# A change to a kernel

A Trainium2 kernel in Tile for eight cores. Each change is traced through the code before it is run; then its result is given, and at the end why.

## The inputs

From the reference program:

~~~python
kernel_name = 'mk_adj_resnorm_d1_adj_1024_871dae'
_drawn_inputs = setup_float32
def setup_float32(seed: int = 0):
    np.random.seed(seed)
    _w = jnp.asarray
    def _rec_inputs():
        import jax
        import jax.numpy as jnp
        _gk = jax.random.key(0)
        x = -0.0002928 + 1 * jax.random.normal(jax.random.fold_in(_gk, 1), (4096, 1024), jnp.float32)
        _a = jax.random.bernoulli(jax.random.fold_in(_gk, 2), 0.00195312, (4096, 4096))
        _af = _a.astype(jnp.float32)
        adj = _af
        return x, adj
    x, adj = _rec_inputs()
    def _L0_gnn_setup():
        import jax, jax.numpy as jnp
        import numpy as np
        N = 4096
        D_IN = 1024
        H = 16
        DH = D_IN // H
        ALPHA = 0.2
        MASK_VAL = -65500.0
        key = jax.random.key(0)
        ks = jax.random.split(key, 7)
        x = jax.random.normal(ks[0], (N, D_IN), dtype=jnp.float32)
        adj = jax.random.randint(ks[1], (N, N), 0, 2).astype(jnp.float32)
        s = 1.0 / np.sqrt(D_IN)
        W_seq = jax.random.normal(ks[2], (D_IN, D_IN), dtype=jnp.float32) * s
        a1 = jax.random.normal(ks[3], (DH,), dtype=jnp.float32) / np.sqrt(DH)
        a2 = jax.random.normal(ks[4], (DH,), dtype=jnp.float32) / np.sqrt(DH)
        W_out = jax.random.normal(ks[5], (D_IN, D_IN), dtype=jnp.float32) * s
        b_out = jax.random.normal(ks[6], (D_IN,), dtype=jnp.float32) * 0.01
        return {'x': x, 'adj': adj, 'W_seq': W_seq, 'a1': a1, 'a2': a2, 'W_out': W_out, 'b_out': b_out}
    _L0_gnn_all = _L0_gnn_setup()
    _L0_gnn_in = {k: v for k, v in _L0_gnn_all.items() if k in ('W_seq', 'a1', 'a2', 'W_out', 'b_out', )}
    del _L0_gnn_all
    return {
        "x": x,
        "adj": adj,
        "L0_gnn_W_seq": _L0_gnn_in["W_seq"],
        "L0_gnn_a1": _L0_gnn_in["a1"],
        "L0_gnn_a2": _L0_gnn_in["a2"],
        "L0_gnn_W_out": _L0_gnn_in["W_out"],
        "L0_gnn_b_out": _L0_gnn_in["b_out"],
    }
def setup_float32(seed=0):
    import zlib
    import numpy as np
    out = dict(_drawn_inputs(seed))
    spreads = {}
    factors = {'L0_gnn_b_out': 6.668}
    for name, (base, spread) in spreads.items():
        noise = np.random.default_rng([zlib.crc32(name.encode()), seed]).standard_normal(out[name].shape)
        drawn = base * np.exp(spread * noise) if base else spread * noise
        out[name] = jnp.asarray(drawn.astype(out[name].dtype))
    for name, factor in factors.items():
        out[name] = (out[name] * factor).astype(out[name].dtype)
    return out
def setup_inputs():
    return {k: jnp.asarray(v).astype(jnp.bfloat16) for k, v in setup_float32(0).items()}
~~~

## The kernel

This version passes the check below.

~~~python
from collections import deque
import concourse.bass as bass
from concourse import mybir
from concourse.masks import make_identity
from concourse.replica_groups import get_cc_xor_peer_info
ALU = mybir.AluOpType
ACTF = mybir.ActivationFunctionType
AX = mybir.AxisListType
BF = mybir.dt.bfloat16
F32 = mybir.dt.float32
F16 = mybir.dt.float16
U32 = mybir.dt.uint32
U16 = mybir.dt.uint16
N, D, H, DH = 4096, 1024, 16, 64
RT = 4
ET = 9
K = 32
F = D + 2 * H
ALPHA = 0.2
GROUPS = [list(range(8))]
def input_shard_spec():
    r = ("core_a", "core_b", "hbm")
    return {"x": (r, None), "adj": (r, None)}
def _rank0_route(arm):
    rank = arm.logical % 8
    peer = get_cc_xor_peer_info(arm.logical, rank, node_id_4=arm.node_id_4)
    route = dict(pid=peer.peer_pid, routing_id=peer.peer_routing_id, dma_engine_mask=peer.peer_dma_mask)
    return rank, route
def _arrivals_at_rank0():
    return sum(bin(get_cc_xor_peer_info(r, r, node_id_4=0).peer_dma_mask).count("1") for r in range(1, 8))
def kernel(tc, ins, outs):
    nc = tc.nc
    x, adj = ins["x"], ins["adj"]
    w_seq, w_out = ins["L0_gnn_W_seq"], ins["L0_gnn_W_out"]
    a1, a2, b_out = ins["L0_gnn_a1"], ins["L0_gnn_a2"], ins["L0_gnn_b_out"]
    out = outs[0]
    table = nc.dram_tensor("seq_table", [8, 512, F], U16)
    table_rows = table[:, :, :].flatten().rearrange("(a b) -> a b", b=F)
    lands = [nc.dram_tensor(f"land{t}", [8, 128, D], BF) for t in range(RT)]
    on0 = nc.sync.partition_id() == 0
    ET_ = mybir.EngineType
    ordered = {ET_.PE, ET_.Activation, ET_.DVE, ET_.Pool}
    with (
        tc.sbuf_pool(name="const", bufs=1) as cp,
        tc.sbuf_pool(name="work", bufs=1) as wp,
        tc.psum_pool(name="big", bufs=3) as pb,
        tc.psum_pool(name="small", bufs=2) as ps,
        tc.manual_schedule(engines=ordered),
    ):
        nc.scalar.preload_act_table_set("natural_log_exp_and_others")
        xt = [cp.tile([128, D], BF, name=f"x{t}") for t in range(RT)]
        wseq = wp.tile([128, 8, D], BF, name="wseq", tag="b16", bufs=2)
        WT = wp.tile([128, 8, 8, 128], BF, name="WT", tag="b16", bufs=2)
        ad = [wp.tile([128, N], BF, name=f"ad{t}", tag="b8", bufs=10) for t in range(RT)]
        wv = w_seq[:, :].rearrange("(k p) n -> p k n", p=128)
        def load_x(t):
            nc.sync.dma_start(out=xt[t][:], in_=x[t * 128:(t + 1) * 128, :])
        def load_adj(t):
            nc.sync.dma_start(out=ad[t][:], in_=adj[t * 128:(t + 1) * 128, :])
        acol = cp.tile([128, 2], BF, name="acol")
        load_adj(0)
        load_x(0)
        for q in range(4):
            nc.sync.dma_start(out=wseq[:, 2 * q:2 * q + 2, :], in_=wv[:, 2 * q:2 * q + 2, :])
            if q == 0:
                for i, av in enumerate((a1, a2)):
                    for hh in range(2):
                        nc.sync.dma_start(out=acol[hh * DH:(hh + 1) * DH, i:i + 1], in_=av[:].unsqueeze(1))
        for t in range(1, RT):
            load_x(t)
        for t in range(1, RT):
            load_adj(t)
        bo = cp.tile([2, D], BF, name="bo")
        nc.vector.memset(bo[:], 1.0)
        nc.scalar.dma_start(out=bo[0:1, :], in_=b_out[:].unsqueeze(0))
        ident = cp.tile([128, 128], BF, name="ident")
        make_identity(nc, ident[:])
        ablk = cp.tile([128, 2, 2], BF, name="ablk")
        nc.vector.memset(ablk[:], 0.0)
        seg_iota = cp.tile([128, 256], BF, name="seg_iota")
        nc.gpsimd.iota(seg_iota[:], [[1, 256]], base=1, channel_multiplier=0, allow_small_or_imprecise_dtypes=True)
        seg_base = cp.tile([128, 16, 8], F32, name="seg_base")
        nc.gpsimd.iota(seg_base[:], [[256, 16], [0, 8]], base=0, channel_multiplier=0, allow_small_or_imprecise_dtypes=True)
        upper = cp.tile([128, 128], BF, name="upper")
        nc.gpsimd.memset(upper[:], 1.0)
        nc.gpsimd.affine_select(out=upper[:], in_=upper[:], compare_op=ALU.is_gt, fill=0.0, base=0, pattern=[[1, 128]], channel_multiplier=-1)
        iota_e = cp.tile([128, ET * 128], F16, name="iota_e")
        nc.gpsimd.iota(iota_e[:], [[1, ET * 128]], base=0, channel_multiplier=0, allow_small_or_imprecise_dtypes=True)
        iota_k = cp.tile([128, K], F32, name="iota_k")
        nc.gpsimd.iota(iota_k[:], [[1, K]], base=0, channel_multiplier=0, allow_small_or_imprecise_dtypes=True)
        epos = cp.tile([128, ET], F32, name="epos")
        nc.gpsimd.iota(epos[:], [[128, ET]], base=0, channel_multiplier=1, allow_small_or_imprecise_dtypes=True)
        ones_r = cp.tile([2, 128], BF, name="ones_r")
        nc.vector.memset(ones_r[:], 1.0)
        ones32 = cp.tile([32, 128], F32, name="ones32")
        nc.vector.memset(ones32[:], 1.0)
        identf = cp.tile([128, 128], F32, name="identf")
        nc.vector.tensor_copy(identf[:], ident[:])
        V = cp.tile([128, RT, K + 1 + H], F32, name="V")
        mine = cp.tile([128, RT, F], U16, name="mine")
        s2v = mine[:, :, D:F].bitcast(F32)
        s2own = cp.tile([128, RT, H], F32, name="s2own")
        s2all = cp.tile([128, 8, RT, H], F32, name="s2all")
        wa = cp.tile([128, 8, 2, 8, 2], BF, name="wa")
        wout = wp.tile([128, 8, D], BF, name="wout", tag="b16", bufs=2)
        xT = [None] * RT
        def x_transpose(t):
            pt = ps.tile([128, 8, 128], BF, name="sm")
            for k in range(8):
                nc.tensor.transpose(pt[:, k, :], xt[t][:, k * 128:(k + 1) * 128], ident[:])
            xT[t] = wp.tile([128, 8, 128], BF, name=f"xT{t}")
            nc.scalar.copy(xT[t][:], pt[:])
        def fold_scores(fill):
            pwa = ps.tile([128, 8, 8, 2, 2], F32, name="sm")
            for g in range(4):
                pt = pb.tile([128, 2, 8, 128], BF, name="mm")
                for kk in range(2):
                    for c in range(8):
                        nc.tensor.transpose(pt[:, kk, c, :], wseq[:, 2 * g + kk, c * 128:(c + 1) * 128], ident[:])
                nc.scalar.copy(WT[:, 2 * g, :, :], pt[:, 0, :, :])
                nc.scalar.copy(WT[:, 2 * g + 1, :, :], pt[:, 1, :, :])
                if g:
                    fold_mm(pwa, g - 1)
            project_seq(0)
            fold_mm(pwa, 3)
            fill(4)
            for q in range(2):
                nc.vector.tensor_copy(wa[:, :, q, :, :], pwa[:, :, :, q, :])
        def fold_mm(pwa, g):
            for k in (2 * g, 2 * g + 1):
                for c in range(8):
                    nc.tensor.matmul(pwa[:, k, c, :, :].rearrange("p a b -> p (a b)"), WT[:, k, c, :], ablk[:].rearrange("p a b -> p (a b)"), start=True, stop=True)
        def project_seq(t):
            sq = pb.tile([128, D], F32, name="mm")
            for k in range(8):
                for hf in range(2):
                    nc.tensor.matmul(sq[:, hf * 512:(hf + 1) * 512], xT[t][:, k, :], wseq[:, k, hf * 512:(hf + 1) * 512], start=(k == 0), stop=(k == 7))
            dst = mine[:, t, 0:D].bitcast(BF)
            nc.scalar.copy(dst.rearrange("p (d h) -> p h d", h=H), sq[:].rearrange("p (h d) -> p h d", h=H))
        def project_scores(t):
            sp = ps.tile([128, 2, H], F32, name="sm")
            for k in range(8):
                nc.tensor.matmul(sp[:].rearrange("p a b -> p (a b)"), xT[t][:, k, :], wa[:, k, :, :, :].rearrange("p q c b -> p (q c b)"), start=(k == 0), stop=(k == 7))
            nc.scalar.copy(s2v[:, t, :], sp[:, 1, :])
            nc.scalar.copy(s2own[:, t, :], sp[:, 1, :])
            nc.scalar.copy(V[:, t, K + 1:], sp[:, 0, :])
        st = [dict() for _ in range(RT)]
        s1e = [cp.tile([128, ET, H], F32, name=f"s1e{t}") for t in range(RT)]
        jidx = [cp.tile([128, ET], U32, name=f"ji{t}") for t in range(RT)]
        onehot = [cp.tile([128, ET, 128], BF, name=f"oh{t}") for t in range(RT)]
        def encode(t, eng, lo=0, hi=16):
            e3 = ad[t][:].rearrange("p (s c) -> p s c", s=16)[:, lo:hi, :]
            eng.tensor_tensor(e3, e3, seg_iota[:].unsqueeze(1).to_broadcast([128, hi - lo, 256]), ALU.mult)
        def segment(t, s):
            if s == 0:
                st[t]["sl"] = wp.tile([128, 16, 8], F32, name="sl", bufs=2)
            nc.vector.max(st[t]["sl"][:, s, :], ad[t][:, s * 256:(s + 1) * 256])
        def slots(t):
            sl = st[t]["sl"]
            mk = wp.tile([128, 16, 8], F32, name="mk", bufs=2)
            deg = wp.tile([128, 1], F32, name="deg", bufs=2)
            degb = wp.tile([128, 1], BF, name="degb", bufs=2)
            half = wp.tile([128, 1], F32, name="half", bufs=2)
            nc.vector.tensor_scalar(mk[:], sl[:], 0.0, None, ALU.is_gt)
            yield 1
            nc.vector.tensor_reduce(deg[:], mk[:].rearrange("p a b -> p (a b)"), AX.X, ALU.add)
            nc.vector.tensor_tensor(mk[:], mk[:], seg_base[:], ALU.mult)
            nc.vector.tensor_copy(degb[:], deg[:])
            nc.vector.tensor_tensor(sl[:], sl[:], mk[:], ALU.add)
            nc.vector.tensor_scalar(half[:], deg[:], 0.5, -0.5, ALU.mult, ALU.add)
            st[t].update(degb=degb, half=half)
            yield 1
            cur = sl[:].rearrange("p a b -> p (a b)")
            for r in range(K // 8):
                nc.vector.max(V[:, t, 8 * r:8 * r + 8], cur)
                yield 1
                if r < K // 8 - 1:
                    nx = wp.tile([128, 128], F32, name="nx", bufs=4)
                    nc.vector.match_replace(nx[:], V[:, t, 8 * r:8 * r + 8], cur, 0.0)
                    cur = nx[:]
                    yield 1
        def ranges(t):
            half = st[t]["half"]
            po = ps.tile([128, 512], F32, name="sm")
            nc.tensor.matmul(po[:, 0:1], upper[:], st[t]["degb"][:], start=True, stop=True)
            yield 1
            nmid = wp.tile([128, 1], F32, name="nmid", bufs=2)
            nc.vector.scalar_tensor_tensor(nmid[:], po[:, 0:1], -1.0, half[:], ALU.mult, ALU.subtract)
            nc.vector.tensor_copy(V[:, t, K:K + 1], po[:, 0:1])
            dist = wp.tile([128, ET * 128], F16, name="dist", bufs=2)
            nc.scalar.activation(dist[:], iota_e[:], ACTF.Abs, bias=nmid[:])
            vh = wp.tile([128, 2, K + 1 + H], BF, name="vh", bufs=2)
            yield 1
            nc.vector.tensor_copy(vh[:, 0, :], V[:, t, :])
            yield 1
            nc.vector.tensor_tensor(vh[:, 1, :], V[:, t, :], vh[:, 0, :], ALU.subtract)
            yield 3
            OT = wp.tile([128, ET, 128], BF, name="OT", bufs=2)
            nc.vector.tensor_scalar(OT[:].rearrange("p a b -> p (a b)"), dist[:], half[:], None, ALU.is_le)
            st[t].update(OT=OT, vh=vh)
        def spread(t):
            OT, vh = st[t]["OT"], st[t]["vh"]
            ev = ps.tile([128, ET, K + 1 + H], F32, name="sm")
            for e in range(ET):
                for q in range(2):
                    nc.tensor.matmul(ev[:, e, :], OT[:, e, :], vh[:, q, :], start=(q == 0), stop=(q == 1))
            pt = pb.tile([128, 2048], BF, name="mm")
            for e in range(ET):
                nc.tensor.transpose(pt[:, e * 128:(e + 1) * 128], OT[:, e, :], ident[:])
            nc.scalar.copy(s1e[t][:], ev[:, :, K + 1:])
            nc.scalar.copy(onehot[t][:].rearrange("p a b -> p (a b)"), pt[:, 0:ET * 128])
            st[t]["ev"] = ev
            yield 5
        def pick(t):
            ev = st[t]["ev"]
            ke = wp.tile([128, ET], F32, name="ke", bufs=2)
            nc.vector.tensor_tensor(ke[:], epos[:], ev[:, :, K], ALU.subtract)
            yield 1
            sel = wp.tile([128, ET, K], F32, name="sel", bufs=2)
            nc.vector.tensor_tensor(sel[:], iota_k[:].unsqueeze(1).to_broadcast([128, ET, K]), ke[:].unsqueeze(2).to_broadcast([128, ET, K]), ALU.is_equal)
            yield 1
            nc.vector.tensor_tensor(sel[:], sel[:], ev[:, :, 0:K], ALU.mult)
            yield 1
            jf = wp.tile([128, ET], F32, name="jf", bufs=2)
            nc.vector.tensor_reduce(jf[:], sel[:], AX.X, ALU.add)
            yield 1
            nc.vector.tensor_scalar(jidx[t][:], jf[:], 1.0, 0.0, ALU.subtract, ALU.max)
        mbc = cp.tile([128, 2 * H], F32, name="mbc")
        def score_range():
            mm2 = wp.tile([128, 2, H], F32, name="mm2")
            s2r = s2all[:].rearrange("p r t h -> p h (r t)")
            nc.vector.tensor_reduce(mm2[:, 1, :], s2r, AX.X, ALU.min)
            nc.vector.tensor_reduce(mm2[:, 0, :], s2r, AX.X, ALU.max)
            nc.vector.tensor_scalar(mm2[:, 1, :], mm2[:, 1, :], -1.0, None, ALU.mult)
            pm = ps.tile([32, 128], F32, name="sm")
            nc.tensor.transpose(pm[:], mm2[:].rearrange("p a b -> p (a b)"), identf[:])
            yield 3
            mx = wp.tile([32, 1], F32, name="mx")
            nc.vector.tensor_reduce(mx[:], pm[:], AX.X, ALU.max)
            yield 1
            dg = wp.tile([32, 32], F32, name="dg")
            nc.vector.tensor_scalar(dg[:], identf[0:32, 0:32], mx[:], None, ALU.mult)
            pm2 = ps.tile([128, 32], F32, name="sm")
            nc.tensor.matmul(pm2[:], ones32[:], dg[:], start=True, stop=True)
            yield 3
            nc.vector.tensor_copy(mbc[:], pm2[:])
        CH = 3
        def gathers(t):
            gs = []
            for c in range(ET // CH):
                G = wp.tile([128, CH, F], U16, name="G", tag="b8", bufs=10)
                for q in range(CH):
                    e = CH * c + q
                    nc.gpsimd.indirect_dma_start(G[:, q, :], None, table_rows, bass.IndirectOffsetOnAxis(ap=jidx[t][:, e:e + 1], axis=0), bounds_check=N - 1, oob_is_err=False)
                gs.append(G)
            st[t]["gs"] = gs
        def weigh(t, parts=1):
            u = wp.tile([128, ET, H], F32, name="u", bufs=2)
            lm = wp.tile([128, ET, H], F32, name="lm", bufs=2)
            w = wp.tile([128, ET, H], BF, name="w", bufs=3)
            st[t]["w"] = w
            nc.vector.tensor_tensor(lm[:], s1e[t][:], mbc[:, 0:H].unsqueeze(1).to_broadcast([128, ET, H]), ALU.add)
            nc.vector.scalar_tensor_tensor(lm[:], lm[:], ALPHA, lm[:], ALU.mult, ALU.max)
            for p in range(parts):
                for c in range(p * 3 // parts, (p + 1) * 3 // parts):
                    cs = slice(CH * c, CH * c + CH)
                    nc.vector.tensor_tensor(u[:, cs, :], st[t]["gs"][c][:, :, D:F].bitcast(F32), s1e[t][:, cs, :], ALU.add)
                ps_ = slice(p * ET // parts, (p + 1) * ET // parts)
                yield 1
                nc.vector.scalar_tensor_tensor(u[:, ps_, :], u[:, ps_, :], ALPHA, u[:, ps_, :], ALU.mult, ALU.max)
                yield 1
                nc.vector.tensor_tensor(u[:, ps_, :], u[:, ps_, :], lm[:, ps_, :], ALU.subtract)
                nc.scalar.activation(w[:, ps_, :], u[:, ps_, :], ACTF.Exp)
                yield 2
        def attend(t, e):
            if e == 0:
                st[t]["acc"] = pb.tile([128, D], F32, name="mm")
                st[t]["den"] = ps.tile([128, H], F32, name="sm")
            acc, den, w, G = st[t]["acc"], st[t]["den"], st[t]["w"], st[t]["gs"][e // CH]
            q = e % CH
            gv = G[:, q, 0:D].bitcast(BF).rearrange("p (d h) -> p d h", h=H)
            nc.vector.tensor_tensor(gv, gv, w[:, e, :].unsqueeze(1).to_broadcast([128, DH, H]), ALU.mult)
            for hf in range(2):
                nc.tensor.matmul(acc[:, hf * 512:(hf + 1) * 512], onehot[t][:, e, :], G[:, q, hf * 512:(hf + 1) * 512].bitcast(BF), start=(e == 0), stop=(e == ET - 1))
            nc.tensor.matmul(den[:], onehot[t][:, e, :], w[:, e, :], start=(e == 0), stop=(e == ET - 1))
        def normalize(t):
            rd = wp.tile([128, H], F32, name="rd", bufs=2)
            nc.vector.tensor_scalar(rd[:], st[t]["den"][:], 1e-30, None, ALU.max)
            nc.vector.reciprocal(rd[:], rd[:])
            hid = wp.tile([128, D], BF, name="hid", bufs=2)
            nc.vector.tensor_tensor(hid[:].rearrange("p (h d) -> p d h", h=H), st[t]["acc"][:].rearrange("p (d h) -> p d h", h=H), rd[:].unsqueeze(1).to_broadcast([128, DH, H]), ALU.mult)
            pt = ps.tile([128, 8, 128], BF, name="sm")
            for k in range(8):
                nc.tensor.transpose(pt[:, k, :], hid[:, k * 128:(k + 1) * 128], ident[:])
            hT = wp.tile([128, 8, 128], BF, name="hT", bufs=2)
            nc.scalar.copy(hT[:], pt[:])
            st[t]["hT"] = hT
        def outproj(t, parts):
            hT = st[t]["hT"]
            po = pb.tile([128, D], F32, name="mm")
            neg = wp.tile([128, D], F32, name="neg")
            ex = wp.tile([128, D], BF, name="ex", bufs=2)
            for p in range(parts):
                for k in range(8):
                    for hf in range(2)[p * 2 // parts:(p + 1) * 2 // parts]:
                        nc.tensor.matmul(po[:, hf * 512:(hf + 1) * 512], hT[:, k, :], wout[:, k, hf * 512:(hf + 1) * 512], start=(k == 0), stop=False)
                for hf in range(2)[p * 2 // parts:(p + 1) * 2 // parts]:
                    nc.tensor.matmul(po[:, hf * 512:(hf + 1) * 512], ones_r[:], bo[:, hf * 512:(hf + 1) * 512], start=False, stop=True)
                sl = slice(p * D // parts, (p + 1) * D // parts)
                nc.scalar.activation(neg[:, sl], po[:, sl], ACTF.Relu, scale=-1.0, bias=1.0)
                nc.scalar.activation(ex[:, sl], neg[:, sl], ACTF.Exp, scale=-1.0)
            st[t].update(po=po, ex=ex)
        def residual(t, parts=1):
            po, ex = st[t]["po"], st[t]["ex"]
            y = wp.tile([128, D], BF, name="y", bufs=2)
            sm = wp.tile([128, 6], F32, name="sm6", bufs=2)
            for p in range(parts):
                sl = slice(p * D // parts, (p + 1) * D // parts)
                nc.vector.tensor_tensor(y[:, sl], po[:, sl], ex[:, sl], ALU.max)
                nc.vector.scalar_tensor_tensor(y[:, sl], y[:, sl], 1.0, xt[t][:, sl], ALU.mult, ALU.add, accum_out=sm[:, 4 + p:5 + p])
            if parts == 2:
                nc.vector.tensor_tensor(sm[:, 4:5], sm[:, 4:5], sm[:, 5:6], ALU.add)
            nc.vector.tensor_scalar(sm[:, 1:2], sm[:, 4:5], -1.0 / D, None, ALU.mult)
            nc.scalar.activation(ex[:], y[:], ACTF.Square, bias=sm[:, 1:2], accum_out=sm[:, 2:3])
            st[t].update(y=y, sm=sm)
        def variance(t):
            sm = st[t]["sm"]
            nc.vector.tensor_scalar(sm[:, 2:3], sm[:, 2:3], 1.0 / D, 1e-5, ALU.mult, ALU.add)
            nc.scalar.activation(sm[:, 2:3], sm[:, 2:3], ACTF.Ln)
            nc.scalar.activation(sm[:, 3:4], sm[:, 2:3], ACTF.Exp, scale=-0.5)
        def scale(t):
            y, sm = st[t]["y"], st[t]["sm"]
            o = wp.tile([128, D], BF, name="o", bufs=3)
            nc.vector.tensor_scalar(o[:], y[:], sm[:, 1:2], sm[:, 3:4], ALU.add, ALU.mult)
            st[t]["o"] = o
        with tc.collective(replica_groups=GROUPS, shared_outs=[table[:, :, :], s2all[:]], sems=RT + 1) as cc:
            def send(t):
                return cc.remote_dma_broadcast_einops(table[:, t * 128:(t + 1) * 128, :], mine[:, t, :], remote_sem=cc.sems[t], repeat="R p f -> S R p f")
            fillers = deque()
            def fill(n):
                for _ in range(n):
                    if fillers:
                        fillers.popleft()()
            def run(*stages):
                for stage in stages:
                    for n in stage:
                        fill(n)
            def queue_tile(t, enc):
                if enc:
                    for lo in range(0, 16, 4):
                        fillers.append(lambda lo=lo: encode(t, nc.vector, lo, lo + 4))
                for q in range(16):
                    fillers.append(lambda q=q: segment(t, q))
            def project(t):
                project_seq(t)
                project_scores(t)
            x_transpose(0)
            queue_tile(0, True)
            fill(4)
            for hh in range(2):
                nc.vector.tensor_copy(ablk[hh * DH:(hh + 1) * DH, :, hh], acol[hh * DH:(hh + 1) * DH, :])
            fill(99)
            run(slots(0))
            queue_tile(1, True)
            fold_scores(fill)
            project_scores(0)
            inc = send(0)
            for t in range(1, RT):
                x_transpose(t)
            project(1)
            send(1)
            encode(3, nc.gpsimd, 0, 4)
            encode(3, nc.gpsimd, 4, 8)
            project(2)
            send(2)
            encode(3, nc.gpsimd, 8, 12)
            project(3)
            inc2 = cc.remote_dma_broadcast_einops(s2all[:].rearrange("p r t h -> p r (t h)"), s2own[:].rearrange("p t h -> p (t h)"), remote_sem=cc.sems[RT], repeat="R p f -> S p R f")
            send(3)
            encode(3, nc.gpsimd, 12, 16)
            fill(99)
            queue_tile(2, True)
            run(slots(1))
            fill(99)
            queue_tile(3, False)
            run(ranges(0), spread(0), pick(0), slots(2), ranges(1))
            cc.wait_inc(cc.sems[RT], inc2, acquire=[s2all[:]])
            run(spread(1), pick(1))
            fill(99)
            rng = score_range()
            fillers.extend([lambda: next(rng, None)] * 4)
            run(slots(3))
            fill(99)
            fillers.append(lambda: None)
            for t in range(RT):
                cc.wait_inc(cc.sems[t], inc, acquire=[table[:, t * 128:(t + 1) * 128, :]])
        arrivals = _arrivals_at_rank0()
        out_v = out[:, :].rearrange("(r t p) f -> t r p f", t=RT, p=128)
        gathers(0)
        gathers(1)
        nc.gpsimd.dma_start(out=wout[:], in_=w_out[:, :].rearrange("(k p) n -> p k n", p=128))
        with tc.collective(replica_groups=GROUPS, shared_outs=[l[:, :, :] for l in lands], sems=RT) as cc:
            def ship(t):
                o = st[t]["o"]
                for arm in tc.SwitchCoreId([mybir.EngineType.Pool], n=128):
                    rank, route = _rank0_route(arm)
                    if rank:
                        cc.remote_dma(lands[t][rank, :, :], o[:], remote_sem=cc.sems[t], **route)
                    elif t == 0:
                        cc.wait_entry_barrier(synchronizes=[lands[t][:, :, :]])
                nc.sync.dma_start(out=out_v[t][0], in_=o[:], cond=on0, cond_hint=True)
            def store(t):
                for arm in tc.SwitchCoreId([mybir.EngineType.Pool], n=128):
                    if arm.logical % 8 == 0:
                        cc.wait_inc(cc.sems[t], arrivals, acquire=[lands[t][:, :, :]])
                nc.sync.dma_start(out=out_v[t][1:8], in_=lands[t][1:8, :, :], cond=on0, cond_hint=True)
            attends = deque(lambda e=e: attend(0, e) for e in range(ET))
            first = weigh(0, 3)
            next(first)
            def start_weigh():
                next(first, None)
            def start_attend():
                attends.popleft()()
            fillers.extend([start_weigh, start_weigh] + [start_weigh, start_attend, start_weigh, start_attend, start_weigh, start_attend] * 2 + [start_attend] * 3)
            run(ranges(2), spread(2), pick(2))
            gathers(2)
            run(ranges(3), spread(3), pick(3))
            gathers(3)
            fill(99)
            run(weigh(1))
            for e in range(2):
                attend(1, e)
            normalize(0)
            for e in range(2, ET):
                attend(1, e)
            run(weigh(2))
            outproj(0, 1)
            for t in range(1, RT + 1):
                def edges(lo, hi):
                    if t + 1 < RT:
                        for e in range(lo, hi):
                            attend(t + 1, e)
                edges(0, 2)
                if t < RT:
                    normalize(t)
                if t == RT - 1:
                    outproj(t - 1, 1)
                edges(2, 5)
                residual(t - 1, 2 if t == RT else 1)
                edges(5, 7)
                variance(t - 1)
                edges(7, 9)
                scale(t - 1)
                if t > 1:
                    store(t - 2)
                ship(t - 1)
                if t + 2 < RT:
                    run(weigh(t + 2))
                if t < RT and t != RT - 2:
                    outproj(t, 2 if t == RT - 1 else 1)
            store(RT - 1)
~~~

## The check

Each version is built for the chip and then run in the instruction-level simulator with its race detector on. The run must end, and the outputs must be finite and agree with the reference within bounds. A version can fail by a data race, a semaphore race, a deadlock, NaN or inf, wrong values, a read of memory that it has not written, or a refusal by the build. The simulator fills memory that was never written with NaN and refuses most reads of bytes that still belong to an earlier tile. Tile gives a tile its slot at its first write; tiles of one tag take their slots in the order in which the code first writes them, while other ready work may be reordered; a deadlock over slots is found when the kernel is built. The race detector takes semaphore waits and drains, with what follows from them, as order. Queue order serves between TensorE's matmuls and transposes, except in the row-tile case below; on another engine it does not order a compute instruction's write after an earlier compute instruction's read, whatever the distance. It also counts as data races, when nothing orders them, two engines on one PSUM bank and 32-partition quadrant, reads included; two matmuls from different row tiles of one tiling mode into one bank and quadrant; and two Pool instructions in which different Q7 cores both read or both write the same 16 partitions, the cores being counted from each operand's start partition. A wait on an engine's compute instruction covers its earlier compute instructions. Most reads of SBUF or PSUM bytes last written under another tensor's name are refused, padding included.

## Change 1, to the kernel above

~~~diff
--- before.py
+++ after.py
@@ -27,7 +27,7 @@
     route = dict(pid=peer.peer_pid, routing_id=peer.peer_routing_id, dma_engine_mask=peer.peer_dma_mask)
     return rank, route
 def _arrivals_at_rank0():
-    return sum(bin(get_cc_xor_peer_info(r, r, node_id_4=0).peer_dma_mask).count("1") for r in range(1, 8))
+    return [bin(get_cc_xor_peer_info(r, r, node_id_4=0).peer_dma_mask).count("1") for r in range(1, 8)]
 def kernel(tc, ins, outs):
     nc = tc.nc
     x, adj = ins["x"], ins["adj"]
@@ -158,9 +158,9 @@
         def slots(t):
             sl = st[t]["sl"]
             mk = wp.tile([128, 16, 8], F32, name="mk", bufs=2)
-            deg = wp.tile([128, 1], F32, name="deg", bufs=2)
-            degb = wp.tile([128, 1], BF, name="degb", bufs=2)
-            half = wp.tile([128, 1], F32, name="half", bufs=2)
+            deg = wp.tile([128, 1], F32, name="deg", bufs=4)
+            degb = wp.tile([128, 1], BF, name="degb", bufs=4)
+            half = wp.tile([128, 1], F32, name="half", bufs=4)
             nc.vector.tensor_scalar(mk[:], sl[:], 0.0, None, ALU.is_gt)
             yield 1
             nc.vector.tensor_reduce(deg[:], mk[:].rearrange("p a b -> p (a b)"), AX.X, ALU.add)
@@ -184,7 +184,7 @@
             po = ps.tile([128, 512], F32, name="sm")
             nc.tensor.matmul(po[:, 0:1], upper[:], st[t]["degb"][:], start=True, stop=True)
             yield 1
-            nmid = wp.tile([128, 1], F32, name="nmid", bufs=2)
+            nmid = wp.tile([128, 1], F32, name="nmid", bufs=4)
             nc.vector.scalar_tensor_tensor(nmid[:], po[:, 0:1], -1.0, half[:], ALU.mult, ALU.subtract)
             nc.vector.tensor_copy(V[:, t, K:K + 1], po[:, 0:1])
             dist = wp.tile([128, ET * 128], F16, name="dist", bufs=2)
@@ -297,26 +297,29 @@
             st[t]["hT"] = hT
         def outproj(t, parts):
             hT = st[t]["hT"]
-            po = pb.tile([128, D], F32, name="mm")
             neg = wp.tile([128, D], F32, name="neg")
             ex = wp.tile([128, D], BF, name="ex", bufs=2)
+            n = D // parts
+            pos = []
             for p in range(parts):
+                po = pb.tile([128, n], F32, name="mm")
+                pos.append(po)
                 for k in range(8):
-                    for hf in range(2)[p * 2 // parts:(p + 1) * 2 // parts]:
-                        nc.tensor.matmul(po[:, hf * 512:(hf + 1) * 512], hT[:, k, :], wout[:, k, hf * 512:(hf + 1) * 512], start=(k == 0), stop=False)
-                for hf in range(2)[p * 2 // parts:(p + 1) * 2 // parts]:
-                    nc.tensor.matmul(po[:, hf * 512:(hf + 1) * 512], ones_r[:], bo[:, hf * 512:(hf + 1) * 512], start=False, stop=True)
-                sl = slice(p * D // parts, (p + 1) * D // parts)
-                nc.scalar.activation(neg[:, sl], po[:, sl], ACTF.Relu, scale=-1.0, bias=1.0)
+                    for q in range(0, n, 512):
+                        nc.tensor.matmul(po[:, q:q + 512], hT[:, k, :], wout[:, k, p * n + q:p * n + q + 512], start=(k == 0), stop=False)
+                for q in range(0, n, 512):
+                    nc.tensor.matmul(po[:, q:q + 512], ones_r[:], bo[:, p * n + q:p * n + q + 512], start=False, stop=True)
+                sl = slice(p * n, (p + 1) * n)
+                nc.scalar.activation(neg[:, sl], po[:], ACTF.Relu, scale=-1.0, bias=1.0)
                 nc.scalar.activation(ex[:, sl], neg[:, sl], ACTF.Exp, scale=-1.0)
-            st[t].update(po=po, ex=ex)
+            st[t].update(po=pos, ex=ex)
         def residual(t, parts=1):
             po, ex = st[t]["po"], st[t]["ex"]
             y = wp.tile([128, D], BF, name="y", bufs=2)
             sm = wp.tile([128, 6], F32, name="sm6", bufs=2)
             for p in range(parts):
                 sl = slice(p * D // parts, (p + 1) * D // parts)
-                nc.vector.tensor_tensor(y[:, sl], po[:, sl], ex[:, sl], ALU.max)
+                nc.vector.tensor_tensor(y[:, sl], po[p][:], ex[:, sl], ALU.max)
                 nc.vector.scalar_tensor_tensor(y[:, sl], y[:, sl], 1.0, xt[t][:, sl], ALU.mult, ALU.add, accum_out=sm[:, 4 + p:5 + p])
             if parts == 2:
                 nc.vector.tensor_tensor(sm[:, 4:5], sm[:, 4:5], sm[:, 5:6], ALU.add)
@@ -345,9 +348,18 @@
                 for stage in stages:
                     for n in stage:
                         fill(n)
+            def merge(*stages):
+                live = list(stages)
+                while live:
+                    for stage in list(live):
+                        n = next(stage, None)
+                        if n is None:
+                            live.remove(stage)
+                        else:
+                            yield n - 1
             def queue_tile(t, enc):
                 if enc:
-                    for lo in range(0, 16, 4):
+                    for lo in range(8 if t == 3 else 0, 16, 4):
                         fillers.append(lambda lo=lo: encode(t, nc.vector, lo, lo + 4))
                 for q in range(16):
                     fillers.append(lambda q=q: segment(t, q))
@@ -365,33 +377,30 @@
             fold_scores(fill)
             project_scores(0)
             inc = send(0)
+            encode(3, nc.gpsimd, 0, 8)
             for t in range(1, RT):
                 x_transpose(t)
             project(1)
             send(1)
-            encode(3, nc.gpsimd, 0, 4)
-            encode(3, nc.gpsimd, 4, 8)
             project(2)
             send(2)
-            encode(3, nc.gpsimd, 8, 12)
             project(3)
             inc2 = cc.remote_dma_broadcast_einops(s2all[:].rearrange("p r t h -> p r (t h)"), s2own[:].rearrange("p t h -> p (t h)"), remote_sem=cc.sems[RT], repeat="R p f -> S p R f")
             send(3)
-            encode(3, nc.gpsimd, 12, 16)
             fill(99)
             queue_tile(2, True)
             run(slots(1))
             fill(99)
-            queue_tile(3, False)
-            run(ranges(0), spread(0), pick(0), slots(2), ranges(1))
+            queue_tile(3, True)
+            run(slots(2), ranges(0), spread(0), pick(0))
+            run(ranges(1), spread(1), pick(1))
+            fill(99)
             cc.wait_inc(cc.sems[RT], inc2, acquire=[s2all[:]])
-            run(spread(1), pick(1))
-            fill(99)
             rng = score_range()
             fillers.extend([lambda: next(rng, None)] * 4)
             run(slots(3))
             fill(99)
-            fillers.append(lambda: None)
+            run(merge(ranges(2), ranges(3)), spread(2), merge(pick(2), spread(3)), pick(3))
             for t in range(RT):
                 cc.wait_inc(cc.sems[t], inc, acquire=[table[:, t * 128:(t + 1) * 128, :]])
         arrivals = _arrivals_at_rank0()
@@ -399,34 +408,34 @@
         gathers(0)
         gathers(1)
         nc.gpsimd.dma_start(out=wout[:], in_=w_out[:, :].rearrange("(k p) n -> p k n", p=128))
-        with tc.collective(replica_groups=GROUPS, shared_outs=[l[:, :, :] for l in lands], sems=RT) as cc:
+        with tc.collective(replica_groups=GROUPS, shared_outs=[l[:, :, :] for l in lands], sems=RT + 6) as cc:
             def ship(t):
                 o = st[t]["o"]
                 for arm in tc.SwitchCoreId([mybir.EngineType.Pool], n=128):
                     rank, route = _rank0_route(arm)
                     if rank:
-                        cc.remote_dma(lands[t][rank, :, :], o[:], remote_sem=cc.sems[t], **route)
+                        cc.remote_dma(lands[t][rank, :, :], o[:], remote_sem=cc.sems[t + rank - 1 if t == RT - 1 else t], **route)
                     elif t == 0:
                         cc.wait_entry_barrier(synchronizes=[lands[t][:, :, :]])
                 nc.sync.dma_start(out=out_v[t][0], in_=o[:], cond=on0, cond_hint=True)
             def store(t):
-                for arm in tc.SwitchCoreId([mybir.EngineType.Pool], n=128):
-                    if arm.logical % 8 == 0:
-                        cc.wait_inc(cc.sems[t], arrivals, acquire=[lands[t][:, :, :]])
-                nc.sync.dma_start(out=out_v[t][1:8], in_=lands[t][1:8, :, :], cond=on0, cond_hint=True)
+                if t < RT - 1:
+                    for arm in tc.SwitchCoreId([mybir.EngineType.Pool], n=128):
+                        if arm.logical % 8 == 0:
+                            cc.wait_inc(cc.sems[t], sum(arrivals), acquire=[lands[t][:, :, :]])
+                    nc.sync.dma_start(out=out_v[t][1:8], in_=lands[t][1:8, :, :], cond=on0, cond_hint=True)
+                else:
+                    for r in range(1, 8):
+                        for arm in tc.SwitchCoreId([mybir.EngineType.Pool], n=128):
+                            if arm.logical % 8 == 0:
+                                cc.wait_inc(cc.sems[t + r - 1], arrivals[r - 1], acquire=[lands[t][r, :, :]])
+                        nc.sync.dma_start(out=out_v[t][r], in_=lands[t][r, :, :], cond=on0, cond_hint=True)
             attends = deque(lambda e=e: attend(0, e) for e in range(ET))
-            first = weigh(0, 3)
-            next(first)
-            def start_weigh():
-                next(first, None)
-            def start_attend():
+            run(weigh(0, 3))
+            while attends:
                 attends.popleft()()
-            fillers.extend([start_weigh, start_weigh] + [start_weigh, start_attend, start_weigh, start_attend, start_weigh, start_attend] * 2 + [start_attend] * 3)
-            run(ranges(2), spread(2), pick(2))
             gathers(2)
-            run(ranges(3), spread(3), pick(3))
             gathers(3)
-            fill(99)
             run(weigh(1))
             for e in range(2):
                 attend(1, e)
~~~

### Trace

1. Hunks in order.
 - `_arrivals_at_rank0` returns a list of seven mask popcounts instead of their sum.
 - `deg`, `degb`, `half`, `nmid`: tags go from 2 to 4 slots.
 - `outproj`/`residual`: one `[128, D]` tile `po` becomes `parts` tiles of `[128, n]`, tag `mm`, kept in the list `pos`.
 - New generator `merge`; `queue_tile` encodes from segment 8 when t is 3.
 - `encode(3, nc.gpsimd, 0, 8)` moves behind `send(0)`; the other Pool encodes go.
 - `slots(2)` moves ahead of `ranges(0)`; the s2all wait moves behind `pick(1)`; `ranges`, `spread` and `pick` of tiles 2 and 3 move into the first collective.
 - Second collective: 10 semaphores. The last tile ships on `cc.sems[t + rank - 1]` and is stored per rank.
 - All nine attends of tile 0 now precede `gathers(2)` and `gathers(3)`.

2. Do 10 semaphores cover the indices? With t=3 and ranks 1 to 7, `t + rank - 1` gives 3 to 9. `sems=RT + 6` gives 0 to 9. Tiles 0 to 2 use 0 to 2, so no semaphore serves two tiles.

3. Can a wait be met by a foreign increment? Sender r at t=3 signals only semaphore 2+r. Rank 0 waits on `cc.sems[t + r - 1]` for `arrivals[r - 1]`: r=1 semaphore 3 entry 0, r=4 semaphore 6 entry 3, r=7 semaphore 9 entry 6. Each has one sender and one shipment. The earlier tiles still wait for `sum(arrivals)`. The list entry is the popcount of the mask that the same sender puts in `dma_engine_mask`, and the old total was the sum of these. How `remote_dma` counts internally is not printed, but a per-sender count is what that sum was made of.

4. Does the store read only acquired rows? `out_v[t][r]` reads `lands[t][r, :, :]` after `acquire=[lands[t][r, :, :]]`, for r=1 to 7. Row 0 is written by no rank and read by none; rank 0 sends `o` directly. `out_v[t]` is r p f, so `out_v[t][r]` is [128, 1024], matching the land row. Whether the collective demands that row 0 of the last land be acquired is not in the printed lines.

5. Can the split `po` run short of PSUM? An `mm` slot is 4 KiB, two banks, from `[128, D]` F32 or `[128, 2048]` BF; three slots make six banks, and `sm` makes two, eight in all. Only `outproj(3, 2)` has two pieces. The `mm` order from the attends is acc0, acc1, po0, acc2, po1, acc3, po2, po3a, po3b. In program order `normalize(3)` reads acc3 and `residual(2)` reads po2 before `outproj(3, 2)` writes. Three slots suffice.

6. Are the piece indices right? Parts 2 gives n=512: p=0 uses `wout` columns 0 to 511, p=1 columns 512 to 1023, `bo` likewise, and `ex[:, sl]` matches. Parts 1 gives n=1024 with q=0 and 512 as before. `residual(t - 1, 2 if t == RT else 1)` uses 2 only for tile 3, so `po[0]` and `po[1]` exist exactly where used. Each 512-column F32 output is one bank. ACT reads `po[p]` and DVE reads it afterwards, since DVE needs `ex`, which comes from `neg`. No two engines meet in that bank.

7. Does `merge` skip or reorder work? Each live stage is advanced once per round until exhausted; it yields n-1, at least 0, so `fill(0)` is harmless. For `merge(ranges(2), ranges(3))`: po2 and its matmul, po3 and its matmul, then nmid2 with the V copy and dist2, nmid3 and dist3, vh2, vh3, then both low halves, then OT2, OT3. The tags `dist`, `vh` and `OT` have two slots and both are free after `spread(1)`.

8. Does `sm` deadlock with two slots? Order: po0, ev0, po1, ev1, pm, pm2, po2, po3, ev2, ev3, den0. The readers of po2 and po3 precede ev2. `spread(2)` writes ev2; `merge(pick(2), spread(3))` takes ev3 into the other slot, while pick(2) still reads ev2. Nothing needs a third slot until den0, which comes after `pick(3)`. `spread(3)` needs `st[3]["OT"]`, set by the finished merge.

9. Is the filler order still complete? `fill(99)` after `slots(1)` drains tile 2's 20 fillers before `slots(2)`. Tile 3 queues 2 encodes plus 16 segments, drained by `fill(99)` after `pick(1)`, before `slots(3)`. `score_range` yields three times, so its four `next` calls reach the `mbc` copy; they come out during `slots(3)` and the following `fill(99)`, ahead of `weigh(0, 3)`, which reads `mbc`. Its s2all read is issued after the moved acquire.

10. Is `ad[3]` encoded once everywhere? Pool does segments 0 to 7, DVE 8 to 11 and 12 to 15. These are disjoint columns. `segment(3, s)` is issued on DVE later, and Tile tracks its dependence on the Pool write. The Pool operands all start at partition 0, so each Q7 core keeps its own 16 partitions; the Trainium skill's warning about consecutive Pool instructions concerns partitions of a different core.

11. Do the small tags survive `slots(2)` before `ranges(0)`? `degb` and `half` of tiles 0, 1 and 2 are live together: three, which two slots would not hold; four do. Afterwards at most two tiles are live together: 1 and 2, then 2 and 3. For `sl`, sl2 and sl3 coexist while sl0 and sl1 are finished. `mk` is sequential.

12. Does the gather tag fit? `b8` has ten slots: ad0 to ad3, three for tile 0 and three for tile 1. `gathers(2)` takes three of the dead ad slots. `gathers(3)` takes the fourth and two of tile 0's G slots, whose attends are now earlier in program order. No cycle: those attends need gathers(0), not later Pool work. jidx 2 and 3 are written before either gather.

13. Is the weighing of tile 0 whole? `run(weigh(0, 3))` finishes all three exponentials into `w` before the first attend. acc0 with den0, then acc1 with den1, fit three and two slots; `normalize(0)` reads den0 before it writes its own `sm` tile.

14. Space, with tiles padded to 32 bytes: b16 32768 + b8 81920 = 114688; the const pool 39584, giving 154272; xT 8192, 162464; sl, mk, deg group, nx, nmid 4608, 167072; dist, vh, OT 9664, 176736; ke, sel, jf, mm2, mx, dg 2848, 179584; u, lm, w, rd 3296, 182880; hid, hT, neg, ex, y 20480, 203360; sm6 and o 6208, 209568. The usable space is about 208 KiB, per the Trainium skill's SBUF page. About 3,200 bytes remain; growth was 256.

15. Weighing: no fault was followed to a failure. The riskiest new access is the per-rank store of `lands[3][r]`, closed by `cc.wait_inc(cc.sems[t + r - 1], arrivals[r - 1], acquire=[lands[t][r, :, :]])` with one sender per semaphore. The residual doubt is an unseen collective check on the unacquired row 0 or on per-sender counts. The forecast is a pass.

Verdict before the run: it passes the check (chance of passing: 84 in 100).

### Result

The version passed the check.

## Why change 1 passed

A near version deadlocked:

~~~text
concourse.bass_interp.DeadlockException: Deadlock detected!
Tile sm_861 (needed by I-862, InstMatmult from kernel.py::236) is waiting for a slot of tag 'sm' (without tag= or offset=, a tile's tag is its name) of pool 'small' (bufs=2); all of that tag's slots are held by sm_792, sm_826.
If the tiles on a line above must be live at the same time, raise bufs= for their tag or give some of them another tag.
Core 0, ins I-864, InstTensorReduce from kernel.py::239 deadlocked waiting for instruction I-862, InstMatmult from kernel.py::236 to complete in instruction I-864
[cut]
~~~

From that version to this one:

~~~diff
--- before.py
+++ after.py
@@ -396,10 +396,10 @@
             run(ranges(1), spread(1), pick(1))
             fill(99)
-            run(slots(3), merge(ranges(2), ranges(3)), spread(2))
             cc.wait_inc(cc.sems[RT], inc2, acquire=[s2all[:]])
             rng = score_range()
             fillers.extend([lambda: next(rng, None)] * 4)
-            run(merge(pick(2), spread(3)), pick(3))
+            run(slots(3))
             fill(99)
+            run(merge(ranges(2), ranges(3)), spread(2), merge(pick(2), spread(3)), pick(3))
             for t in range(RT):
                 cc.wait_inc(cc.sems[t], inc, acquire=[table[:, t * 128:(t + 1) * 128, :]])
~~~

The place that could most easily break is the two-slot tag `sm`. `score_range` needs it for `pm` and `pm2`, while `spread(2)` and `spread(3)` hold it with `ev`.

This version queues the four `next(rng, None)` fillers immediately before `run(slots(3))`. That generator yields 1 nine times and takes no `sm` tile, so all four fillers run there. `ev0` and `ev1` have had their last reads in `pick(0)` and `pick(1)`. Only then does `run(merge(ranges(2), ranges(3)), spread(2), merge(pick(2), spread(3)), pick(3))` start, with no fillers left.

The near version queued the fillers just before `run(merge(pick(2), spread(3)), pick(3))`. `spread(3)` ends with `yield 5`, `merge` passes on 4, and `fill(4)` runs all of `score_range` while both `ev` tiles are held: sm_792 and sm_826, with sm_861 as `pm`. I-862, from line 236, is its transpose and I-864, from line 239, the `mx` reduction. DVE keeps code order under `tc.manual_schedule(engines=ordered)`, so the later reads of `ev2` and `ev3` in `pick` queue behind I-864 and free no slot.

The rule comes from the message: a tile waits until its tag has a slot. That deadlock was found before any program reached a chip.

The trace in hindsight. Step 8 decided it: its order puts `pm` and `pm2` before `ev2`, the very order that the near version lost. Step 9 supplies the reason, but this phrase is false: "come out during `slots(3)` and the following `fill(99)`". `slots(3)` yields nine times, the four fillers go with the first four yields, and that `fill(99)` finds nothing. The same step credits tile 3's 18 fillers to the `fill(99)` after `pick(1)`, which also finds nothing: `slots(2)` takes nine, `ranges(0)` six and `spread(0)` the last three. Of tile 2's 20, nine go during `slots(1)` and eleven are left for the `fill(99)` behind it.

Step 15 ranked the per-rank store as riskiest and left this order unnamed. Steps 3 and 4 left two doubts on unseen code, the counting per sender and the unacquired row 0; the pass settles both for this check. The space total of step 14 recounts to 209568 bytes with about 3,200 left.

To carry over. When queued filler work is moved to other generators, list for each yield which fillers run there and which slots of a shared tag are held. A filler that takes a slot must not run while all the tag's slots are held and the readers that free them come later, behind a reader of the filler's own tile, on an engine kept in code order.
